# A change to a kernel

A Trainium2 kernel in raw Bass. Each change is traced through the code before it is run; then its result is given, and at the end why.

## The inputs

The reference program's inputs, by name, type and shape:

~~~text
x: float32 [6250, 512]
src: int32 [100000]
dst: int32 [100000]
L0_gnn_W1: float32 [512, 256]
L0_gnn_b1: float32 [256]
L0_gnn_W2: float32 [256, 512]
L0_gnn_b2: float32 [512]
L0_mix_kqv_w: float32 [512, 1536]
L0_mix_kqv_b: float32 [1536]
L0_mix_proj_w: float32 [512, 512]
L0_mix_proj_b: float32 [512]
L0_mix_n1_g: float32 [512]
L0_mix_n1_b: float32 [512]
L0_mix_n2_g: float32 [512]
L0_mix_n2_b: float32 [512]
L0_mix_mlp_w1: float32 [512, 512]
L0_mix_mlp_b1: float32 [512]
L0_mix_mlp_w2: float32 [512, 512]
L0_mix_mlp_b2: float32 [512]
L0_mix_w: float32 [256, 512]
L0_ffn_fc1_w: float32 [256, 512]
L0_ffn_fc1_b: float32 [256]
L0_ffn_fc2_w: float32 [256, 256]
L0_ffn_fc2_b: float32 [256]
~~~

## The kernel

This version passes the check below. Parts that the changes do not touch are left out, as marked.

~~~python
from contextlib import ExitStack
import numpy as np
import concourse.bass as bass
from concourse import mybir
F32, F32R, F16, I32, U16 = mybir.dt.float32, mybir.dt.float32r, mybir.dt.float16, mybir.dt.int32, mybir.dt.uint16
ALU, ACT = mybir.AluOpType, mybir.ActivationFunctionType
N, D, E = 6250, 512, 100000
P, NT = 125, 50
STEPS = NT // 2
HID, M, HL = 256, 256, 256
KC, KH = D // 128, HID // 128
RW = HID + 1
EDGE_ROWS, EDGE_COLS = P, E // P
COLS = 1024
PAIRS = E // 256 + NT
BP = 4
BATCHES = PAIRS // BP
RING = 3 * BP
# ... lines 19 to 25 stand in the diff
SORT = [(level, bit) for level in range(1, 18) for bit in reversed(range(level))]
def sort_ops(i):
    return sum((4 if bit == level - 1 and level < 17 else 2) + turned(k) for k, (level, bit) in enumerate(SORT[:i]))
# ... lines 29 to 35 stand in the diff
        end = at + 1
        while end < len(SORT) and end - at < per_step and not turned(end):
            end += 1
# ... lines 39 to 45 stand in the diff
    turn, second, between = 8, [10] * STEPS, 8
    start, third, lag = turn + sum(second) + between, [], 1
# ... lines 48 to 59 left out
class Step:
    def __init__(self, phase, u):
# ... lines 62 to 68 stand in the diff
def build_program(nc, d):
    ctx = ExitStack()
    with ctx:
        def sb(name, words, dt=F32):
            return ctx.enter_context(nc.sbuf_tensor("sb_" + name, [128, words], dt))
        def new_sem(name):
            return ctx.enter_context(nc.semaphore("s_" + name))
        events, counters = {}, []
        def sem(name):
            counters.append(new_sem(name))
            return counters[-1]
        def ev(name):
            if name not in events:
                events[name] = new_sem("ev_" + name)
# ... lines 83 to 96 stand in the diff
        sb("others", STEP_WORDS + CONST_WORDS - 2 * XT_WORDS)
        LATE = WEIGHTS[:, 0:LATE_WORDS]
        EDGE = WEIGHTS[:, LATE_WORDS:LATE_WORDS + EDGE_WORDS]
        ATT = WEIGHTS[:, LATE_WORDS + EDGE_WORDS:]
        def carver(region):
            at = [0]
            def take(*shape, dt=F32):
                n = int(np.prod(shape))
                words = n if dt in (F32, I32) else (n + 1) // 2
                v = region[:, at[0]:at[0] + words]
                at[0] += (words + 7) // 8 * 8
                assert at[0] <= region.shape[1] + 7, (at[0], region.shape)
                if dt is not F32:
                    v = v.bitcast(dt)
                    if dt is F16:
                        v = v[:, 0:n]
                if len(shape) == 2:
                    v = v.rearrange("p (a b) -> p a b", b=shape[1])
                elif len(shape) == 3:
                    v = v.rearrange("p (a b c) -> p a b c", b=shape[1], c=shape[2])
                return v
# ... lines 118 to 124 stand in the diff
        raw_a = carver(ATT)
        k_raw, kt_raw, folded_k = raw_a(KC, D), raw_a(KC, D), raw_a(KC, M)
        at_start = carver(ACC)
        at_start(6000)
        gnn1_raw = at_start(KC, HID)
        src_i, dst_i, src_row = at_start(EDGE_COLS, dt=I32), at_start(EDGE_COLS, dt=I32), at_start(EDGE_COLS)
        lane_row, src_key = at_start(EDGE_COLS), at_start(EDGE_COLS, dt=I32)
        at_turn = carver(ATT[:, 0:ATT_WORDS // 2])
        dst_f, src_f, pick = at_turn(COLS), at_turn(COLS), at_turn(4, PAIRS)
        key_bits = at_turn(COLS, dt=I32)
# ... lines 135 to 142 stand in the diff
        edge = carver(EDGE)
        keys = [edge(COLS), edge(COLS)]
        last_bits, last_tile, within = edge(4, dt=I32), edge(4), edge(4, NT)
        in_edge = carver(EDGE)
        iota_g, past = in_edge(PAIRS), in_edge(PAIRS, dt=F16)
# ... lines 148 to 151 left out
        ident = const(128)
        pmat = const(KH, D)
        b1_bc, bv_bc, bvp_bc, mb2_bc, b2_bc, fb2_bc = (
            const(HID), const(D), const(D), const(D), const(D), const(HL))
        bk_bc, bkw_bc, bq_bc, bqw_bc = pmat[:, 0], pmat[:, 1, 0:M], mb2_bc, b2_bc[:, 0:M]
        gram_k, gram_q, half_k, half_q = (pmat[:, 1, M + 8 * i:M + 8 * i + 4] for i in range(4))
# ... lines 158 to 160 left out
        n1g, n1b, n2g, n2b = const(KC), const(KC), const(KC), const(KC)
        kqb, m1b, f1b, mean_w = const(2 * KC), const(KC), const(2), const(128)
        iota_p = const(P)
        pair_off = const(PAIRS, dt=I32)
        sum_x, nmean, ssq = const(NT), const(NT), const(NT)
        s1, s12, sinv12, nm12, tmp_a, tmp_b = (const(NT) for _ in range(6))
# ... lines 167 to 169 left out
        after_tile, end_g, part4 = const(1), const(1), const(4)
        ks_bc = const(M)
        zero_row = const(M)
        mvs, tiny, quiet, pool_tiny = const(2, 2), const(1), const(2), const(2)
        s1_ = carver(STEP)
        s1_(2, KC, 2 * P)
        xt = s1_(2, KC, 2 * P)
        xh, xl = (v[:, :].rearrange("p (s c r) -> p s c r", s=2, c=KC) for v in (XH, XL))
        x_in = s1_(2, 2, D)
# ... lines 179 to 187 stand in the diff
        s3_ = carver(STEP)
        x3, y3, h3, gT3 = s3_(2, 2, D), s3_(2, 2, D), s3_(2, D), s3_(KC, 2 * P)
# ... lines 190 to 196 left out
        bank = [ctx.enter_context(nc.psum_tensor(f"bank{i}", [128, 512], F32)) for i in range(6)]
        BA, BB, BC, BD, BE, BF = bank
        turn_bank = ctx.enter_context(nc.psum_tensor("turn_bank", [128, COLS], F32))
        BG, BH = turn_bank[:, 0:512], turn_bank[:, 512:1024]
# ... lines 201 to 203 left out
        table = nc.dram_tensor("hidden_rows", [N, RW], F32).ap()
        y_d = nc.dram_tensor("y_rows", [N, D], F32).ap()
        z_d = nc.dram_tensor("z_rows", [N, D], F32).ap()
        chunks = lambda t: t.rearrange("(c p) n -> p c n", p=128)
        kqv = chunks(d["L0_mix_kqv_w"])
        col = lambda t: t.rearrange("(c p) -> p c", p=128)
        all_engines = sem("phase_end")
# ... lines 211 to 226 stand in the diff
            "h_rows", "h_transposed", "hT", "features", "features_copied", "r_read", "r_rows", "kp_added",
            "hk_products", "q_scaled", "q_transposed", "qT", "y_products", "y_read", "z_sums", "z_rows",
            "mlp2_products", "one_hots", "group_products", "groups_added", "x_high"))
        a_tr, a_t, a_mm = sem("acc_transposed"), sem("accT"), sem("w2_products")
        y_ok = pair("y_rows")
        with_b2, x1_ok, var_ok, rs_ok, llr, ll_tr, ll_t, f1, gl, f2, dl, xu, o_ok = (sem(n) for n in (
            "z_with_b2", "x1_rows", "x1_variances", "x1_inverse_roots", "ll_rows", "ll_transposed", "llT", "fc1",
            "gelu", "fc2", "delta", "x1_scaled", "out_rows"))
        def phase_end(eng, n):
            eng.drain().then_inc(all_engines, 1)
            eng.wait_ge(all_engines, 4 * n + 1)
        ev_fc = sem("fc_in")
        dve_self, pool_self = sem("dve_self"), sem("pool_self")
        dve_own = [sem(f"dve_own{i}") for i in range(4)]
# ... lines 241 to 262 stand in the diff
            table_v = rows(table)
# ... lines 264 to 275 stand in the diff
                sp.wait_ge(w_mm, t.g * 2 + 3)
                load_xt(passes[t.n + 2])
# ... lines 278 to 283 stand in the diff
            for t in each_step(2):
                if t.u + 2 < STEPS:
                    sp.wait_ge(v_mm, t.u + 2)
                    load_xt(passes[t.n + 2])
                store_y(t)
            sp.wait_ge(v_mm, STEPS + 1)
# ... lines 290 to 331 left out
            for t, s in ((mb2_bc, "L0_mix_mlp_b2"), (b2_bc, "L0_gnn_b2")):
                sp.dma_start(t[:, :], d[s].partition_broadcast(128)).then_inc(rows_in, 16)
            sp.dma_start(interp, chunks(d["c_interp"])).then_inc(ev_fc, 16)
            sp.dma_start(fc1_t, chunks(d["fc1_t"])).then_inc(ev_fc, 16)
            for v in range(LAST):
                late_io(v)
            for k in range(3):
# ... lines 339 to 355 stand in the diff
                inst.then_inc(pool_self, 1)
                pool.wait_ge(pool_self, pool_n[0] + 1)
            pool.memset(neg_half[:, :], -0.5)
            pool_seq(pool.memset(pos_half[:, :], 0.5))
            def row_scales(t):
                cols = slice(t.u * 2, t.u * 2 + 2)
                pool.wait_ge(st_sq, t.u + 2)
                pool.tensor_scalar(var4[0:P, 0], ssq[0:P, cols], 1.0 / D, EPS1, ALU.mult, ALU.add)
                pool_seq(pool.tensor_scalar(var4[0:P, 1], ssq[0:P, cols], (1.0 + EPS2) / D, EPS1 * EPS2, ALU.mult, ALU.add))
                pool.tensor_tensor(s1[0:P, cols], var4[0:P, 0], neg_half[0:P, :], ALU.pow)
# ... lines 366 to 380 stand in the diff
            pool.wait_ge(ev("rows_listed"), 1)
# ... lines 382 to 394 stand in the diff
            def roots(t):
                pool.wait_ge(var_ok, t.u + 2)
                pool.tensor_tensor(rs[0:P, t.s], ve[0:P, t.s], neg_half[0:P, :], ALU.pow).then_inc(rs_ok, 1)
            for v in range(LAST):
                gathers(TURN + sum(SECOND) + BETWEEN + sum(THIRD[:v]) + RING)
                if 0 <= v - LAG + 1 < STEPS:
                    roots(each_step(0)[v - LAG + 1])
        @block.tensor
# ... lines 403 to 409 stand in the diff
                return mm
            def bias_row(row, raw):
# ... lines 412 to 419 stand in the diff
                    for k in range(KC):
                        pe.matmul(cols[:, c:c + 1], raw[:, k, c * 128:(c + 1) * 128], n1b[:, k:k + 1],
                                  start=k == 0, stop=k == KC - 1)
                for c in range(KC):
                    for k in range(KC):
                        mm = pe.matmul(folds[c // 2][:, (c % 2) * M:(c % 2 + 1) * M], raw_t[:, k, c * 128:(c + 1) * 128],
                                       wt[:, k, :], start=k == 0, stop=k == KC - 1)
                mm.then_inc(ev(name + "_raw"), 1)
            def means(name, raw, folded, bias, wt, banks):
                pe.wait_ge(ev(name + "_gained"), 1)
                mean(banks[0], raw, D)
                mean(banks[1], folded, M)
                for k in range(KC):
                    mm = pe.matmul(banks[2][:, 0:M], bias[:, k, :], wt[:, k, :], start=k == 0, stop=k == KC - 1)
                mm.then_inc(ev(name + "_mean"), 1)
            def next_step(t):
                return Step(t.phase, t.u + 1)
            def product(bk, t, m, parts, off, n):
                rhs = lambda h, c: parts[:, h, c, off:off + n].bitcast(F32R)
                for c in range(KC):
                    high, low = (v[:, t.b, c, m * P:(m + 1) * P].bitcast(F32R) for v in (xh, xl))
                    pe.matmul(bk, high, rhs(0, c), start=c == 0, stop=False)
# ... lines 442 to 483 stand in the diff
                    mm = pe.transpose(turn_bank[:, b * 128:(b + 1) * 128], keys[i % 2][:, b * 128:(b + 1) * 128], ident[:, :])
                mm.then_inc(sort_tr, 1)
            def turn_for(part):
                if part < len(SORT_PARTS) and turned(SORT_PARTS[part][0]):
                    turn_keys(SORT_PARTS[part][0])
            def sort_part(u):
# ... lines 490 to 494 left out
                elif u == SORTED + 2:
                    pe.wait_ge(ev("past"), 1)
                    pe.matmul(BH[:, 0:PAIRS], ones_h[0:NT, :], past[0:NT, :], start=True, stop=True).then_inc(ev("pe_tiles"), 1)
# ... lines 498 to 505 left out
            def phase1(t, last):
                k_products(t, 1)
                turn_for(2 * t.u)
# ... lines 509 to 514 stand in the diff
                    for m in (0, 1):
                        mm = pe.matmul((BC, BD)[k // 2][:, (k % 2) * M:(k % 2 + 1) * M],
# ... lines 517 to 523 stand in the diff
            for bk in (BC, BD):
                mm = pe.matmul(bk[:, :], zero_row[0:1, 0:128], zero_row[0:1, :].unsqueeze(1).to_broadcast([1, 2, M]), start=False, stop=True)
            mm.then_inc(ev("pe_hk"), 1)
            pe.wait_ge(kadd, STEPS + 1)
            pe.wait_ge(w_ok, STEPS * 2 + 1)
# ... lines 529 to 531 left out
            def q_products(t, m):
                if m == 0:
                    pe.wait_ge(split, t.n + 2)
                    pe.wait_ge(w_ok, t.g * 2 + 1)
                pe.wait_ge(sq, t.g * 2 + 1)
                product((BA, BG)[m][0:P, :], t, m, w2_parts, WQ, D).then_inc(k_mm, 1)
                product(BB[0:P, m * M:(m + 1) * M], t, m, w2_parts, WQW, M).then_inc(w_mm, 1)
            group_at = [0]
            def groups(count):
                for n in range(group_at[0], group_at[0] + count):
                    if n % BP == 0:
                        pe.wait_ge(hits, n // BP + 2)
                    pe.wait_ge(gathered[n % RING], 32 * (n // RING + 1))
                    if n >= 2:
# ... lines 546 to 552 stand in the diff
                banks, some = (BC, BD), SECOND[t.u] // 5
# ... lines 554 to 562 left out
                mm.then_inc(v_mm, 1)
# ... lines 564 to 587 left out
            for c in range(KC):
                bk = (BC, BD)[c // 2][:, (c % 2) * M:(c % 2 + 1) * M]
# ... lines 590 to 627 left out
            def features(t, i):
                bk = (BA, BB)[i]
# ... lines 630 to 721 left out
        def _(act):
            act.wait_ge(ev("counters_set"), 1)
            act.wait_ge(ev("consts"), 1)
            def stats(t):
                act.wait_ge(x_ld[t.b], t.loads * 16 + 17)
                act.wait_ge(st_sq, t.u + 1)
                for i in (0, 1):
                    act.activation(stat_junk[0:P, i], x_in[0:P, t.b, i], ACT.Copy,
                                   accum_out=sum_x[0:P, bass.ds(t.u * 2 + i, 1)]).then_inc(st_sum, 1)
                act.wait_ge(st_sum, t.u * 2 + 3)
                act.activation(nmean[0:P, bass.ds(t.u * 2, 2)], sum_x[0:P, bass.ds(t.u * 2, 2)], ACT.Copy,
                               scale=-1.0 / D).then_inc(st_mean, 1)
                act.wait_ge(st_mean, t.u + 2)
                for i in (0, 1):
                    mm = act.activation(stat_junk[0:P, i], x_in[0:P, t.b, i], ACT.Square, bias=nmean[0:P, bass.ds(t.u * 2 + i, 1)],
                                        accum_out=ssq[0:P, bass.ds(t.u * 2 + i, 1)])
                mm.then_inc(st_sq, 1)
            def copy_hT(t, dst):
                for i, bk in ((0, BF), (1, BG)):
                    act.wait_ge(tr, t.g * 2 + i + 2)
                    act.copy(dst[:, t.s, 2 * i:2 * i + 2, :].rearrange("p a b -> p (a b)"), bk[:, 0:500]).then_inc(h_t, 1)
            def exps(t, banks, used):
                for m in (0, 1):
                    act.wait_ge(k_mm, t.g * 2 + m + 2)
                    act.activation(kk[0:P, m], banks[m][0:P, :], ACT.Square, scale=s12[0:P, t.u * 2 + m:t.u * 2 + m + 1],
                                   accum_out=hsq[0:P, m:m + 1]).then_inc(sq, 1)
                act.wait_ge(sq, t.g * 2 + 3)
                act.activation(nxd[0:P, :], hsq[0:P, :], ACT.Copy, scale=-0.5).then_inc(nx, 1)
                act.wait_ge(nx, t.g + 2)
                used(t)
                for m in (0, 1):
                    act.wait_ge(w_ok, t.g * 2 + m + 2)
                    act.activation(kp[0:P, m], kw[0:P, m], ACT.Exp, bias=nxd[0:P, m:m + 1]).then_inc(ex, 1)
            def next_step(t):
                return Step(t.phase, t.u + 1)
            def high_parts(t, used, value):
# ... lines 758 to 782 stand in the diff
                        mm = act.copy(w2_parts[:, 0, :, off:off + n].bitcast(F32R), raw)
                    mm.then_inc(ev("qv_high"), 1)
            def phase2(t, last):
                exps(t, (BA, BG), lambda t: act.wait_ge(qn, t.u + 1))
                act.wait_ge(qt, t.u + 2)
                act.wait_ge(y_mm, t.u + 1)
                act.copy(qpT.rearrange("p a b -> p (a b)"), BF[:, 0:500]).then_inc(qtc, 1)
# ... lines 790 to 807 left out
            def copy_accT(t):
                act.wait_ge(a_tr, t.u + 2)
                act.wait_ge(a_mm, t.u + 1)
                act.copy(accT.rearrange("p a b -> p (a b)"), BF[:, 0:500]).then_inc(a_t, 1)
            def copy_llT(t):
                act.wait_ge(ll_tr, t.u + 2)
                act.wait_ge(f1, t.u + 1)
                act.copy(llT.rearrange("p a b -> p (a b)"), BC[:, 0:2 * P]).then_inc(ll_t, 1)
# ... lines 816 to 831 left out
            for v in range(LAST):
# ... lines 833 to 847 left out
                if a == 2:
                    act.wait_ge(ev("pe_fc1"), 1)
                    act.activation(fc1e.rearrange("p a b -> p (a b)"), BC[:, :], ACT.Copy, scale=0.5).then_inc(ev("a_fc1"), 1)
# ... lines 851 to 853 left out
        def _(dve):
            dve.wait_ge(ev("counters_set"), 1)
            n_self = [0]
            def seq(inst):
                n_self[0] += 1
                inst.then_inc(dve_self, 1)
                dve.wait_ge(dve_self, n_self[0] + 1)
# ... lines 861 to 902 left out
            def sort_stage(i):
# ... lines 904 to 906 left out
                dve.wait_ge(sort_ok, sort_n[0] + 1)
                a_at, b_at, target = keys[i % 2], keys[i % 2], keys[(i + 1) % 2]
                if turned(i):
# ... lines 910 to 912 left out
                    dve.wait_ge(sort_ok, sort_n[0] + 1)
# ... lines 914 to 923 left out
            def sort_stages(first, last):
                for i in range(first, last):
                    sort_stage(i)
# ... lines 927 to 929 left out
            def split_parts(raw, parts, off, n):
                high, low = (parts[:, h, :, off:off + n] for h in (0, 1))
                seq(dve.tensor_copy(high.bitcast(F32R), raw))
                seq(dve.tensor_tensor(low.bitcast(F32R), raw, high, ALU.subtract))
            def centre(raw, bk, n):
                seq(dve.tensor_tensor(raw, raw, bk[:, 0:n].unsqueeze(1).to_broadcast([128, KC, n]), ALU.subtract))
            def gain(raw):
                for k in range(KC):
                    mm = dve.tensor_scalar(raw[:, k, :], raw[:, k, :], n1g[:, k:k + 1], None, ALU.mult)
                return mm
            def low_parts(t):
                dve.wait_ge(x_high, t.n + 2)
                dve.tensor_tensor(xl[:, t.b].bitcast(F32R), xt[:, t.b], xh[:, t.b], ALU.subtract).then_inc(split, 1)
            def gains(name, raw, folded, bias, row, kq_cols, cols, row_bank, folds):
                dve.wait_ge(ev(name + "_raw"), 1)
                dve.tensor_tensor(row[:, :], row[:, :], row_bank[:, :], ALU.add)
                seq(dve.tensor_tensor(kq_cols, kq_cols, cols[:, 0:KC], ALU.add))
                for k in range(KC):
                    dve.tensor_copy(bias[:, k, :], kq_cols[:, k:k + 1].to_broadcast([128, 128]))
                for c in range(KC):
                    dve.tensor_scalar(folded[:, c, :], folds[c // 2][:, (c % 2) * M:(c % 2 + 1) * M],
                                      n1g[:, c:c + 1], None, ALU.mult)
                seq(gain(raw))
                dve.drain().then_inc(ev(name + "_gained"), 1)
            def centre_with_bias(name, raw, folded, row, w_row, gram, half, unused, banks):
                dve.wait_ge(ev(name + "_mean"), 1)
                centre(raw, banks[0], D)
                for k in range(KC):
                    mm = dve.scalar_tensor_tensor(out=unused[:, k], in0=raw[:, k, :], scalar=1.0, in1=row[:, :],
                                                  op0=ALU.mult, op1=ALU.mult, accum_out=gram[:, k:k + 1])
                seq(mm)
                seq(dve.scalar_tensor_tensor(out=unused[:, 0], in0=row[:, :], scalar=-0.5, in1=row[:, :],
                                             op0=ALU.mult, op1=ALU.mult, accum_out=half[:, 0:1]))
                dve.tensor_scalar(w_row[:, :], banks[2][:, 0:M], half[:, 0:1], None, ALU.add)
                for k in range(KC):
# ... lines 965 to 1016 stand in the diff
                def start(self, t):
                    self.t, self.n = t, 0
                def __call__(self, inst):
                    self.n += 1
                    inst.then_inc(self.sem, 1)
                def wait(self):
                    dve.wait_ge(self.sem, self.t.u * self.per + self.n + 1)
            def next_step(t):
                return Step(t.phase, t.u + 1)
            def split_x(t, used, value, own):
                dve.wait_ge(xt_ld[t.b], t.loads * 16 + 17)
                dve.wait_ge(used, value + 1)
                own(dve.tensor_copy(xh[:, t.b].bitcast(F32R), xt[:, t.b]))
                own.wait()
                dve.tensor_tensor(xl[:, t.b].bitcast(F32R), xt[:, t.b], xh[:, t.b], ALU.subtract).then_inc(split, 1)
            def kqw_rows(t, m, bk, row, ready):
                dve.wait_ge(w_mm, t.g * 2 + ready + 1)
                dve.wait_ge(ex, t.g * 2 + 1)
                dve.scalar_tensor_tensor(out=kw[0:P, m], in0=bk, scalar=s12[0:P, t.u * 2 + m:t.u * 2 + m + 1],
                                         in1=row[0:P, :], op0=ALU.mult, op1=ALU.add).then_inc(w_ok, 1)
            own1 = Chain(dve_own[0], 1)
            class Once:
                def __call__(self, inst):
# ... lines 1040 to 1046 stand in the diff
                    last_keys = sorted_keys.bitcast(I32).rearrange("p (q c) -> p q c", c=256)[:, :, 255]
                    ts(last_bits, last_keys, SRC_BITS + 7, ALU.logical_shift_right)
# ... lines 1049 to 1056 left out
                elif u == SORTED + 1:
                    dve.wait_ge(ev("pe_ends"), 1)
                    seq(dve.tensor_tensor(end_g[0:NT, :], BG[0:NT, 0:1], after_tile[0:NT, :], ALU.add))
                    dve.wait_ge(iota_in, 16)
                    dve.tensor_scalar(past[0:NT, :], iota_g[0:NT, :], end_g[0:NT, 0:1], None, ALU.is_ge).then_inc(ev("past"), 1)
                elif u == SORTED + 2:
# ... lines 1063 to 1069 left out
                    dve.drain().then_inc(ev("picks"), 1)
# ... lines 1071 to 1075 left out
                elif u == SORTED + 4:
                    dve.wait_ge(ev("pe_lanes"), 1)
                    for h, bk in ((0, BG), (1, BH)):
                        mm = dve.tensor_tensor(lane_of[:, :, h], bk[:, 0:PAIRS], tile_at, ALU.add)
                    seq(mm)
                    dve.drain().then_inc(ev("rows_listed"), 1)
# ... lines 1082 to 1095 stand in the diff
                dve.tensor_tensor(kps[0:P], kps[0:P], kp[0:P], ALU.add).then_inc(kadd, 1)
                sort_part(2 * t.u + 1)
# ... lines 1098 to 1105 left out
            def add_groups(count):
                for n in range(added[0], added[0] + count):
# ... lines 1108 to 1115 left out
                    dst = ACC[0:P, bass.ds(offs[n], RW)]
                    dve.tensor_tensor(dst, dst, (BE, BH)[n % 2][0:P, 0:RW], ALU.add).then_inc(g_add, 1)
# ... lines 1118 to 1120 left out
            dve.wait_ge(w_mm, STEPS * 2 + 1)
# ... lines 1122 to 1128 left out
            dve.drain().then_inc(ev("hk"), 1)
# ... lines 1130 to 1135 left out
            dve.drain().then_inc(ev("qv_split"), 1)
# ... lines 1137 to 1154 left out
            dve.drain().then_inc(ev("kptv"), 1)
# ... lines 1156 to 1159 left out
            dve.drain().then_inc(ev("pmat"), 1)
# ... lines 1161 to 1307 left out
def shape_constants():
    k = np.arange(128)
    c = {
        "after_tile": (k + 1).astype(np.float32)[:, None],
        "part4": (4 * k[:, None] + np.arange(4)).astype(np.float32),
        "iota_g": np.tile(np.arange(PAIRS, dtype=np.float32), (128, 1)),
        "iota_p": np.tile(np.arange(P, dtype=np.float32), (128, 1)),
# ... lines 1315 to 1342 left out
~~~

## The check

Each version is built for the chip and then run in the instruction-level simulator with its race detector on. The run must end, and the outputs must be finite and agree with the reference within bounds. A version can fail by a data race, a semaphore race, a deadlock, NaN or inf, wrong values, a read of memory that it has not written, or a refusal by the build. The simulator fills memory that was never written with NaN and refuses most reads of bytes that still belong to an earlier tile.

## Change 1, to the kernel above

~~~diff
--- before.py
+++ after.py
@@ -19,7 +19,7 @@
 DST_BITS, SRC_BITS = 13, 13
 KEY_BASE, BLANK_TILE = 1024, 60
 ROUND = 12582912.0
-WK, WKW = 0, D
+WK, WR, WKW = 0, D, D + HID
 WQ, WV, WQW = 0, D, 2 * D
 EPS1, EPS2, EPS_ATTN = 1e-5, 1e-3, 1e-8
 assert PAIRS % BP == 0 and EDGE_ROWS * EDGE_COLS == E
@@ -29,7 +29,7 @@
 def turned(i):
     level, bit = SORT[i]
     return level >= 10 and bit in (level - 1, 6)
-PRESORT = 26
+PRESORT = 15
 def sort_schedule(per_step):
     at, chunks = PRESORT, []
     while at < len(SORT):
@@ -39,7 +39,7 @@
         chunks.append((at, end))
         at = end
     return chunks
-SORT_PARTS = sort_schedule(4)
+SORT_PARTS = sort_schedule(5)
 SORTED = (len(SORT_PARTS) + 1) // 2
 assert SORTED <= STEPS - 6
 def pair_counts():
@@ -62,7 +62,7 @@
         self.phase, self.u = phase, u
         self.j, self.s = u // 2, u % 2
         self.g = u + STEPS * max(0, phase - 1)
-        self.n = u + STEPS * phase
+        self.n = self.g
         self.b, self.loads = self.n % 2, self.n // 2
 def each_step(phase):
     return [Step(phase, u) for u in range(STEPS)]
@@ -83,14 +83,12 @@
             return events[name]
         ACC = sb("acc", NT * RW)
         STEP_WORDS, CONST_WORDS = 12736, 6600
-        W1K_WORDS, WR_WORDS = 2 * KC * (D + M), 2 * KC * HID + 8
-        EDGE_WORDS, LATE_WORDS, ATT_WORDS = 2560, W1K_WORDS + WR_WORDS, 2 * KC * (2 * D + M)
+        EDGE_WORDS, LATE_WORDS, ATT_WORDS = 2560, 2 * KC * (D + HID + M), 2 * KC * (2 * D + M)
         with ExitStack() as shared:
             WEIGHTS, STEP, CONST = (shared.enter_context(nc.sbuf_tensor("sb_" + name, [128, words], F32)) for name, words in (
                 ("weights", LATE_WORDS + EDGE_WORDS + ATT_WORDS), ("step", STEP_WORDS), ("const", CONST_WORDS)))
         XT_WORDS = 2 * KC * 2 * P
-        W1_PARTS = sb("w1_parts", W1K_WORDS)
-        WR_PARTS = sb("wr_parts", WR_WORDS)
+        W1_PARTS = sb("w1_parts", LATE_WORDS)
         sb("edge_part", EDGE_WORDS)
         W2_PARTS = sb("w2_parts", ATT_WORDS)
         XH, XL = sb("x_high", XT_WORDS), sb("x_low", XT_WORDS)
@@ -118,7 +116,6 @@
             return take
         acc = ACC[:, :].rearrange("p (t f) -> p t f", f=RW)
         w1_parts = W1_PARTS[:, :].rearrange("p (h c n) -> p h c n", h=2, c=KC)
-        wr_parts = WR_PARTS[:, 0:2 * KC * HID].rearrange("p (h c n) -> p h c n", h=2, c=KC)
         w2_parts = W2_PARTS[:, :].rearrange("p (h c n) -> p h c n", h=2, c=KC)
         w2_raw = ATT[:, ATT_WORDS // 2:].rearrange("p (c n) -> p c n", c=KC)
         q_raw, v_raw, folded_q = w2_raw[:, :, WQ:WQ + D], w2_raw[:, :, WV:WV + D], w2_raw[:, :, WQW:WQW + M]
@@ -135,8 +132,7 @@
         tile_at = key_bits[:, 0:PAIRS].bitcast(F32)
         in_groups = carver(LATE)
         hit = [in_groups(2 * BP, P), in_groups(2 * BP, P)]
-        last_slots, first_slots = in_groups(2 * RING - 8, RW), carver(LATE[:, W1K_WORDS:])(8, RW)
-        slot = lambda n, h: (first_slots[:, n % RING * 2 + h] if n % RING < 4 else last_slots[:, n % RING * 2 + h - 8])
+        ring = in_groups(2 * RING, RW)
         late = carver(ATT)
         mlp1_w, mlp2_w = late(KC, D), late(KC, D)
         gnn2_w, fc1e, fc2_w, hT3 = late(KH, D), late(2, HL), late(2, HL), late(2, KC, 2 * P)
@@ -179,9 +175,10 @@
         y_out = x_in
         kk, kw, kp, kpn, kps = s1_(2, D), s1_(2, M), s1_(2, M), s1_(2, M), s1_(2, M)
         hsq, nxd, den, rden = s1_(2), s1_(2), s1_(2), s1_(2)
-        qpT, stat_junk, proj_w = s1_(KH, 2 * P), s1_(2, D), s1_(KC, D)
-        rt, junk, qt_raw = kp, kps, proj_w
+        rt, stat_junk, proj_w = s1_(2, HID), s1_(2, D), s1_(KC, D)
+        junk, qt_raw = kps, proj_w
         words = lambda v: v.rearrange("p a b -> p (a b)")
+        qpT = words(rt)[:, 0:KH * 2 * P].rearrange("p (c r) -> p c r", c=KH)
         wt = words(kk).rearrange("p (c n) -> p c n", c=KC)
         vb4, vb_k, vb_q = (words(v).rearrange("p (c n) -> p c n", c=KC) for v in (kw, kpn, kps))
         hk, kptv = x_in[:, 0].rearrange("p a (b c) -> p (a b) c", c=M), x_in[:, 1].rearrange("p a (b c) -> p (a b) c", c=M)
@@ -211,16 +208,16 @@
         pair = lambda name: [sem(name + "0"), sem(name + "1")]
         e_in, c_in, proj_in, late_in, rows_in = (sem(n) for n in (
             "edges_in", "sort_consts_in", "proj_in", "late_in", "late_rows_in"))
-        r_in, w_in, w2_in, v_in, iota_in = (new_sem(n) for n in (
-            "r_weights_in", "k_weights_in", "q_weights_in", "v_weights_in", "slot_numbers_in"))
+        gnn_in, r_in, w_in, w2_in, v_in, iota_in = (new_sem(n) for n in (
+            "r_weights_in", "norm_weights_in", "k_weights_in", "q_weights_in", "v_weights_in", "slot_numbers_in"))
         x_ld, xt_ld, x3_ld, y_ld = (pair(n) for n in ("x_in", "xT_in", "x3_in", "y_in"))
         r_st, y_st, z_st = (sem("r_stored"), *(pair(n) for n in ("y_stored", "z_stored")))
         z_ld, o_st = ([sem(f"{n}{k}") for k in range(3)] for n in ("z_in", "out_stored"))
         gathered = [new_sem(f"gathered{k}") for k in range(RING)]
         st_sum, st_mean, st_sq, scaled = (sem(n) for n in ("stat_sums", "stat_means", "stat_squares", "row_scales"))
         sort_ok, sort_tr = sem("sort_exchanges"), sem("keys_transposed")
-        split, r_mm, k_mm, w_mm, w_ok, sq, ex, nx, v_mm, kpn_ok = (sem(n) for n in (
-            "x_split", "r_products", "kq_products", "kqw_products", "kqw_rows", "kq_squared", "exps",
+        split, k_mm, w_mm, w_ok, sq, ex, nx, v_mm, kpn_ok = (sem(n) for n in (
+            "x_split", "kq_products", "kqw_products", "kqw_rows", "kq_squared", "exps",
             "square_sums", "v_products", "kp_scaled"))
         (h_rows, tr, h_t, feat, feat_c, r_up, r_ok, kadd, hk_mm, qn, qt, qtc,
          y_mm, y_read, zadd, z_ok, m_mm, hits, g_mm, g_add, x_high) = (sem(n) for n in (
@@ -241,22 +238,23 @@
         block = ctx.enter_context(nc.Block())
         @block.sync
         def _(sp):
-            for c in counters:
-                sp.sem_inc(c, 1)
-            sp.sem_inc(ev("counters_set"), 1)
-            sp.dma_start(src_i[0:P], d["src"].rearrange("(p j) -> p j", p=P)).then_inc(e_in, 16)
-            sp.dma_start(dst_i[0:P], d["dst"].rearrange("(p j) -> p j", p=P)).then_inc(e_in, 16)
-            for t, s in ((ident, "ident"), (iota_p, "iota_p"), (after_tile, "after_tile"), (part4, "part4")):
-                sp.dma_start(t[:, :], d["c_" + s]).then_inc(c_in, 16)
             def load_rows(t):
                 sp.dma_start(x_in[0:P, t.b], x_d[:, t.u * 2:t.u * 2 + 2, :]).then_inc(x_ld[t.b], 16)
             def load_xt(t):
                 sp.dma_start(xt[:, t.b].rearrange("p a b -> p (a b)"),
                              d["x_t"][:, t.u * (KC * 2 * P):(t.u + 1) * (KC * 2 * P)]).then_inc(xt_ld[t.b], 16)
-            passes = [t for phase in range(3) for t in each_step(phase)]
-            for t in passes[0:2]:
-                load_xt(t)
-                load_rows(t)
+            passes = each_step(1) + each_step(2)
+            load_xt(passes[0])
+            sp.dma_start(src_i[0:P], d["src"].rearrange("(p j) -> p j", p=P)).then_inc(e_in, 16)
+            sp.dma_start(dst_i[0:P], d["dst"].rearrange("(p j) -> p j", p=P)).then_inc(e_in, 16)
+            for c in counters:
+                sp.sem_inc(c, 1)
+            sp.sem_inc(ev("counters_set"), 1)
+            load_rows(passes[0])
+            load_xt(passes[1])
+            load_rows(passes[1])
+            for t, s in ((ident, "ident"), (iota_p, "iota_p"), (after_tile, "after_tile"), (part4, "part4")):
+                sp.dma_start(t[:, :], d["c_" + s]).then_inc(c_in, 16)
             for t, s in ((fb2_bc, d["L0_ffn_fc2_b"].partition_broadcast(128)), (n2g, col(d["L0_mix_n2_g"])),
                          (n2b, col(d["L0_mix_n2_b"])), (m1b, col(d["L0_mix_mlp_b1"])), (f1b, col(d["L0_ffn_fc1_b"]))):
                 sp.dma_start(t[:], s, allow_slow_non_contiguous=True).then_inc(rows_in, 16)
@@ -264,12 +262,6 @@
             def store_r(t):
                 sp.wait_ge(r_ok, t.u + 2)
                 sp.dma_start(table_v[:, t.u * 2:t.u * 2 + 2, :], acc[0:P, t.u * 2:t.u * 2 + 2, :]).then_inc(r_st, 16)
-            for t in each_step(0):
-                sp.wait_ge(r_mm, t.u + 2)
-                load_xt(passes[t.n + 2])
-                sp.wait_ge(st_sq, t.u + 2)
-                load_rows(passes[t.n + 2])
-                store_r(t)
             sp.wait_ge(ev("q_raw"), 1)
             sp.dma_start(proj_w, chunks(d["L0_mix_proj_w"])).then_inc(proj_in, 16)
             for t in each_step(1):
@@ -278,6 +270,7 @@
                 if t.u + 2 < STEPS:
                     sp.wait_ge(hk_mm, t.u + 2)
                     load_rows(passes[t.n + 2])
+                store_r(t)
             def store_y(t):
                 sp.wait_ge(y_ok[t.s], t.j + 2)
                 sp.dma_start(rows(y_d)[:, t.u * 2:t.u * 2 + 2, :], y_out[0:P, t.s]).then_inc(y_st[t.s], 16)
@@ -339,17 +332,22 @@
                 sp.wait_ge(o_st[k], 16 * len(range(k, STEPS, 3)) + 1)
         @block.gpsimd
         def _(pool):
-            pool.wait_ge(ev("counters_set"), 1)
             blank = float(np.array((KEY_BASE + BLANK_TILE) << (SRC_BITS + 7) | 127 << DST_BITS, np.int32).view(np.float32))
-            for odd, value in ((0, blank), (1, -blank)):
-                pool.memset(keys[0].rearrange("p (h c) -> p h c", c=2)[:, :, odd], value).then_inc(ev("blanks"), 1)
             def loads(done, pairs):
                 for t, s in pairs:
                     pool.dma_start(t, s, allow_slow_non_contiguous=True).then_inc(done, 16)
-            loads(r_in, ((gnn1_raw, chunks(d["L0_gnn_W1"])), (n1b, col(d["L0_mix_n1_b"])), (n1g, col(d["L0_mix_n1_g"])),
-                         (b1_bc, d["L0_gnn_b1"].partition_broadcast(128))))
+            loads(gnn_in, ((gnn1_raw, chunks(d["L0_gnn_W1"])),))
+            loads(r_in, ((b1_bc, d["L0_gnn_b1"].partition_broadcast(128)), (n1b, col(d["L0_mix_n1_b"])),
+                         (n1g, col(d["L0_mix_n1_g"]))))
+            pool.wait_ge(ev("counters_set"), 1)
+            for odd, value in ((0, blank), (1, -blank)):
+                pool.memset(keys[0].rearrange("p (h c) -> p h c", c=2)[:, :, odd], value).then_inc(ev("blanks"), 1)
             loads(w_in, ((k_raw, kqv[:, :, 0:D]), (kt_raw, chunks(d["kq_t"][0:D, :])), (wt, chunks(d["w_t"])),
                          (kqb, col(d["L0_mix_kqv_b"][0:2 * D])), (bk_bc, d["L0_mix_kqv_b"][0:D].partition_broadcast(128))))
+            loads(w2_in, ((q_raw, kqv[:, :, D:2 * D]), (qt_raw, chunks(d["kq_t"][D:2 * D, :])),
+                          (bq_bc, d["L0_mix_kqv_b"][D:2 * D].partition_broadcast(128))))
+            loads(v_in, ((v_raw, kqv[:, :, 2 * D:3 * D]), (bv_bc, d["L0_mix_kqv_b"][2 * D:3 * D].partition_broadcast(128)),
+                         (bvp_bc, d["L0_mix_proj_b"].partition_broadcast(128))))
             pool_n = [0]
             def pool_seq(inst):
                 pool_n[0] += 1
@@ -366,15 +364,8 @@
                 pool.tensor_tensor(sinv12[0:P, cols], var4[0:P, 1], pos_half[0:P, :], ALU.pow)
                 pool.tensor_tensor(s12[0:P, cols], var4[0:P, 1], neg_half[0:P, :], ALU.pow).then_inc(scaled, 1)
                 pool.wait_ge(scaled, t.u + 2)
-            for t in each_step(0):
+            for t in each_step(1):
                 row_scales(t)
-                if t.u == 1:
-                    loads(w2_in, ((q_raw, kqv[:, :, D:2 * D]), (qt_raw, chunks(d["kq_t"][D:2 * D, :])),
-                                  (bq_bc, d["L0_mix_kqv_b"][D:2 * D].partition_broadcast(128))))
-                if t.u == 3:
-                    loads(v_in, ((v_raw, kqv[:, :, 2 * D:3 * D]),
-                                 (bv_bc, d["L0_mix_kqv_b"][2 * D:3 * D].partition_broadcast(128)),
-                                 (bvp_bc, d["L0_mix_proj_b"].partition_broadcast(128))))
             pool.wait_ge(sort_ok, sort_ops(len(SORT)) + 1)
             pool.dma_start(iota_g, d["c_iota_g"]).then_inc(iota_in, 16)
             pool.wait_ge(r_st, 16 * STEPS + 1)
@@ -382,13 +373,13 @@
             issued = [0]
             def gathers(end):
                 for n in range(issued[0], min(end, PAIRS)):
-                    if n == 4:
+                    if n == 0:
                         pool.wait_ge(w_mm, STEPS * 2 + 1)
                     if n >= RING:
                         pool.wait_ge(g_mm, n - RING + 2)
                     for h in (0, 1):
                         pool.indirect_dma_start(
-                            out=slot(n, h), out_offset=None, in_=table,
+                            out=ring[:, n % RING * 2 + h], out_offset=None, in_=table,
                             in_offset=bass.IndirectOffsetOnAxis(ap=row_of[:, n, h:h + 1], axis=0)
                             ).then_inc(gathered[n % RING], 16)
                 issued[0] = max(issued[0], min(end, PAIRS))
@@ -403,7 +394,6 @@
         def _(pe):
             pe.wait_ge(ev("counters_set"), 1)
             pe.wait_ge(ev("consts"), 1)
-            pe.wait_ge(c_in, 4 * 16 + 1)
             def mean(bk, raw, n):
                 for k in range(KC):
                     mm = pe.matmul(bk[:, 0:n], mean_w[:, :], raw[:, k, 0:n], start=k == 0, stop=k == KC - 1)
@@ -412,8 +402,8 @@
                 for k in range(KC):
                     mm = pe.matmul(row[:, :], vb4[:, k, :], raw[:, k, :], start=k == 0, stop=k == KC - 1)
                 return mm
-            pe.wait_ge(r_in, 4 * 16)
-            mean(BC, gnn1_raw, HID).then_inc(ev("gnn1_mean"), 1)
+            pe.wait_ge(gnn_in, 16)
+            mean(BA, gnn1_raw, HID).then_inc(ev("gnn1_mean"), 1)
             def raw_products(name, raw, raw_t, wt, cols, row, folds):
                 bias_row(row, raw)
                 for c in range(KC):
@@ -442,42 +432,32 @@
                     pe.matmul(bk, high, rhs(1, c), start=False, stop=False)
                     mm = pe.matmul(bk, low, rhs(0, c), start=False, stop=c == KC - 1)
                 return mm
-            def r_products(t):
-                pe.wait_ge(split, t.n + 2)
-                pe.wait_ge(r_up, max(0, t.u - 1) * 2 + 1)
-                for m in (0, 1):
-                    mm = product((BA, BB)[t.u % 2][0:P, m * HID:(m + 1) * HID], t, m, wr_parts, 0, HID)
-                mm.then_inc(r_mm, 1)
+            pe.wait_ge(w_in, 5 * 16)
+            pe.wait_ge(ev("bias_in"), 1)
+            raw_products("k", k_raw, kt_raw, wt, BC, BD, (BE, BF))
+            pe.wait_ge(w2_in, 3 * 16)
             pe.wait_ge(ev("gnn1_split"), 1)
-            for t in each_step(0):
-                r_products(t)
-                if t.u == 1:
-                    pe.wait_ge(w_in, 5 * 16)
-                    pe.wait_ge(ev("bias_in"), 1)
-                    raw_products("k", k_raw, kt_raw, wt, BC, BD, (BE, BF))
-                if t.u == 5:
-                    means("k", k_raw, folded_k, vb_k, wt, (BE, BF, BC))
-                if t.u == 9:
-                    pe.wait_ge(w2_in, 3 * 16)
-                    pe.wait_ge(ev("k_split"), 1)
-                    raw_products("q", q_raw, qt_raw, wt, BC, BD, (BE, BF))
-                if t.u == 11:
-                    pe.wait_ge(v_in, 3 * 16)
-                    bias_row(BG, v_raw).then_inc(ev("v_raw"), 1)
-                if t.u == 14:
-                    means("q", q_raw, folded_q, vb_q, wt, (BE, BF, BC))
-                    pe.wait_ge(ev("v_gained"), 1)
-                    mean(BH, v_raw, D).then_inc(ev("v_mean"), 1)
-            pe.wait_ge(ev("qv_centred"), 1)
-            for bk in (BC, BD):
-                pe.matmul(bk[:, :], zero_row[0:1, 0:128], zero_row[0:1, :].unsqueeze(1).to_broadcast([1, 2, M]), start=True, stop=False)
+            raw_products("q", q_raw, qt_raw, wt, BG, BH, (BA, BB))
+            means("k", k_raw, folded_k, vb_k, wt, (BE, BF, BD))
+            pe.wait_ge(v_in, 3 * 16)
+            bias_row(BC, v_raw).then_inc(ev("v_raw"), 1)
+            means("q", q_raw, folded_q, vb_q, wt, (BG, BH[:, 0:M], BH[:, M:2 * M]))
+            pe.wait_ge(ev("v_gained"), 1)
+            mean(BC, v_raw, D).then_inc(ev("v_mean"), 1)
+            pe.wait_ge(ev("k_split"), 1)
+            def open_sums():
+                pe.wait_ge(ev("qv_centred"), 1)
+                for bk in (BC, BD):
+                    pe.matmul(bk[:, :], zero_row[0:1, 0:128], zero_row[0:1, :].unsqueeze(1).to_broadcast([1, 2, M]),
+                              start=True, stop=False)
             def k_products(t, m):
                 if m == 0:
                     pe.wait_ge(split, t.n + 2)
                 pe.wait_ge(sq, t.g * 2 + 1)
                 product((BA, BE)[m][0:P, :], t, m, w1_parts, WK, D).then_inc(k_mm, 1)
                 pe.wait_ge(w_ok, t.g * 2 + 1)
-                product((BB, BF)[m][0:P, 0:M], t, m, w1_parts, WKW, M).then_inc(w_mm, 1)
+                pe.wait_ge(r_up, t.u * 2 + 1)
+                product((BB, BF)[m][0:P, :], t, m, w1_parts, WR, HID + M).then_inc(w_mm, 1)
             def turn_keys(i):
                 pe.wait_ge(sort_ok, sort_ops(i) + 1)
                 for b in range(8):
@@ -509,6 +489,9 @@
                 sort_part(t.u)
                 if not last:
                     k_products(next_step(t), 0)
+                turn_for(2 * t.u + 1)
+                if t.u == 0:
+                    open_sums()
                 pe.wait_ge(x_ld[t.b], t.loads * 16 + 17)
                 pe.wait_ge(kpn_ok, t.u + 2)
                 for k in range(KC):
@@ -517,7 +500,7 @@
                                        x_in[0:P, t.b, m, k * 128:(k + 1) * 128], kpn[0:P, m, :],
                                        start=False, stop=False)
                 mm.then_inc(hk_mm, 1)
-                turn_for(2 * t.u + 1)
+            pe.wait_ge(c_in, 4 * 16 + 1)
             k_products(Step(1, 0), 0)
             for t in each_step(1):
                 phase1(t, t.u == STEPS - 1)
@@ -546,7 +529,7 @@
                         pe.wait_ge(g_add, n)
                     for h in (0, 1):
                         mm = pe.matmul((BE, BH)[n % 2][0:P, 0:RW], hit[n // BP % 2][:, n % BP * 2 + h, :],
-                                       slot(n, h), start=h == 0, stop=h == 1)
+                                       ring[:, n % RING * 2 + h], start=h == 0, stop=h == 1)
                     mm.then_inc(g_mm, 1)
                 group_at[0] += count
             def phase2(t, last):
@@ -758,25 +741,23 @@
                 act.wait_ge(xt_ld[t.b], t.loads * 16 + 17)
                 act.wait_ge(used, value + 1)
                 act.copy(xh[:, t.b].bitcast(F32R), xt[:, t.b]).then_inc(x_high, 1)
-            high_parts(Step(0, 0), r_mm, 0)
-            stats(Step(0, 0))
-            for t in each_step(0):
-                if t.u + 1 < STEPS:
-                    high_parts(next_step(t), r_mm, t.u)
-                    stats(next_step(t))
-                act.wait_ge(r_up, t.u * 2 + 3)
-                act.activation(acc[0:P, t.u * 2:t.u * 2 + 2, 0:HID], rt[0:P], ACT.Relu).then_inc(r_ok, 1)
-            act.wait_ge(scaled, STEPS + 1)
-            high_parts(Step(1, 0), r_mm, STEPS - 1)
+            high_parts(Step(1, 0), w_mm, 0)
+            stats(Step(1, 0))
+            stats(Step(1, 1))
             for t in each_step(1):
                 if t.u + 1 < STEPS:
-                    high_parts(next_step(t), *((r_mm, STEPS) if t.u == 0 else (w_mm, t.u * 2)))
+                    high_parts(next_step(t), w_mm, t.u * 2)
+                act.wait_ge(scaled, t.u + 2)
                 exps(t, (BA, BE), lambda t: act.wait_ge(kadd, t.u + 1))
                 act.wait_ge(ex, t.g * 2 + 3)
                 act.wait_ge(hk_mm, t.u + 1)
                 for m in (0, 1):
                     mm = act.activation(kpn[0:P, m], kp[0:P, m], ACT.Copy, scale=s12[0:P, t.u * 2 + m:t.u * 2 + m + 1])
                 mm.then_inc(kpn_ok, 1)
+                act.wait_ge(r_up, t.u * 2 + 3)
+                act.activation(acc[0:P, t.u * 2:t.u * 2 + 2, 0:HID], rt[0:P], ACT.Relu).then_inc(r_ok, 1)
+                if 0 < t.u < STEPS - 1:
+                    stats(next_step(t))
                 if t.u == SORTED + 5:
                     act.wait_ge(ev("rows_listed"), 1)
                     for raw, off, n in ((v_raw, WV, D), (q_raw, WQ, D), (folded_q, WQW, M)):
@@ -965,52 +946,38 @@
                     mm = dve.scalar_tensor_tensor(out=folded[:, k, :], in0=folded[:, k, :], scalar=gram[:, k:k + 1],
                                                   in1=banks[1][:, 0:M], op0=ALU.subtract, op1=ALU.subtract)
                 seq(mm)
-            dve.wait_ge(r_in, 4 * 16)
+            dve.wait_ge(r_in, 3 * 16)
             for k in range(KC):
                 dve.tensor_copy(vb4[:, k, :], n1b[:, k:k + 1].to_broadcast([128, 128]))
             dve.drain().then_inc(ev("bias_in"), 1)
+            sort_stages(0, 3)
             dve.wait_ge(ev("gnn1_mean"), 1)
-            centre(gnn1_raw, BC, HID)
-            split_parts(gnn1_raw, wr_parts, 0, HID)
+            centre(gnn1_raw, BA, HID)
+            split_parts(gnn1_raw, w1_parts, WR, HID)
             seq(dve.memset(acc[0:P, :, HID:RW], 1.0))
             dve.drain().then_inc(ev("gnn1_split"), 1)
-            low_parts(Step(0, 0))
-            w1_unused = LATE[:, 0:KC * D].rearrange("p (c n) -> p c n", c=KC)
+            sort_stages(3, 8)
+            gains("k", k_raw, folded_k, vb_k, bk_bc, kqb[:, 0:KC], BC, BD, (BE, BF))
+            sort_stages(8, 13)
+            gains("q", q_raw, folded_q, vb_q, bq_bc, kqb[:, KC:2 * KC], BG, BH, (BA, BB))
+            dve.wait_ge(ev("v_raw"), 1)
+            seq(dve.tensor_tensor(bv_bc[:, :], bv_bc[:, :], BC[:, :], ALU.add))
+            dve.tensor_tensor(bvp_bc[:, :], bvp_bc[:, :], bv_bc[:, :], ALU.add)
+            seq(gain(v_raw))
+            dve.drain().then_inc(ev("v_gained"), 1)
+            low_parts(Step(1, 0))
+            w1_unused = LATE.rearrange("p (h c n) -> p h c n", h=2, c=KC)[:, 0, :, WK:WK + D]
             w2_unused = ATT[:, 0:KC * D].rearrange("p (c n) -> p c n", c=KC)
-            sort_stages(0, 2)
-            for t in each_step(0):
-                if t.u + 1 < STEPS:
-                    low_parts(Step(0, t.u + 1))
-                if 0 < t.u:
-                    sort_stages(1 + t.u, 2 + t.u)
-                if t.u == 3:
-                    gains("k", k_raw, folded_k, vb_k, bk_bc, kqb[:, 0:KC], BC, BD, (BE, BF))
-                elif t.u == 7:
-                    centre_with_bias("k", k_raw, folded_k, bk_bc, bkw_bc, gram_k, half_k, w1_unused, (BE, BF, BC))
-                    split_parts(k_raw, w1_parts, WK, D)
-                    split_parts(folded_k, w1_parts, WKW, M)
-                    dve.drain().then_inc(ev("k_split"), 1)
-                elif t.u == 11:
-                    gains("q", q_raw, folded_q, vb_q, bq_bc, kqb[:, KC:2 * KC], BC, BD, (BE, BF))
-                elif t.u == 13:
-                    dve.wait_ge(ev("v_raw"), 1)
-                    seq(dve.tensor_tensor(bv_bc[:, :], bv_bc[:, :], BG[:, :], ALU.add))
-                    dve.tensor_tensor(bvp_bc[:, :], bvp_bc[:, :], bv_bc[:, :], ALU.add)
-                    seq(gain(v_raw))
-                    dve.drain().then_inc(ev("v_gained"), 1)
-                elif t.u == 16:
-                    centre_with_bias("q", q_raw, folded_q, bq_bc, bqw_bc, gram_q, half_q, w2_unused, (BE, BF, BC))
-                    dve.wait_ge(ev("v_mean"), 1)
-                    centre(v_raw, BH, D)
-                    dve.drain().then_inc(ev("qv_centred"), 1)
-                dve.wait_ge(r_mm, t.u + 2)
-                dve.wait_ge(scaled, t.u + 2)
-                dve.wait_ge(r_ok, t.u + 1)
-                for m in (0, 1):
-                    dve.scalar_tensor_tensor(out=rt[0:P, m], in0=(BA, BB)[t.u % 2][0:P, m * HID:(m + 1) * HID],
-                                             scalar=s1[0:P, t.u * 2 + m:t.u * 2 + m + 1],
-                                             in1=b1_bc[0:P, :], op0=ALU.mult, op1=ALU.add).then_inc(r_up, 1)
-            assert PRESORT == 1 + STEPS
+            centre_with_bias("k", k_raw, folded_k, bk_bc, bkw_bc, gram_k, half_k, w1_unused, (BE, BF, BD))
+            split_parts(k_raw, w1_parts, WK, D)
+            split_parts(folded_k, w1_parts, WKW, M)
+            dve.drain().then_inc(ev("k_split"), 1)
+            sort_stages(13, PRESORT)
+            def q_and_v():
+                centre_with_bias("q", q_raw, folded_q, bq_bc, bqw_bc, gram_q, half_q, w2_unused, (BG, BH[:, 0:M], BH[:, M:2 * M]))
+                dve.wait_ge(ev("v_mean"), 1)
+                centre(v_raw, BC, D)
+                dve.drain().then_inc(ev("qv_centred"), 1)
             class Chain:
                 def __init__(self, s, per):
                     self.sem, self.per = s, per
@@ -1040,7 +1007,6 @@
                     seq(inst)
                 def wait(self):
                     pass
-            seq(dve.memset(kps[0:P], 0.0))
             def rank_part(u):
                 if u == SORTED:
                     dve.wait_ge(sort_ok, sort_n[0] + 1)
@@ -1082,14 +1048,19 @@
             def sort_part(part):
                 if part < len(SORT_PARTS):
                     sort_stages(*SORT_PARTS[part])
-            dve.wait_ge(x_high, STEPS + 2)
-            low_parts(Step(1, 0))
             for t in each_step(1):
                 own1.start(t)
+                if t.u == 0:
+                    q_and_v()
+                    seq(dve.memset(kps[0:P], 0.0))
                 if t.u + 1 < STEPS:
                     low_parts(next_step(t))
-                for m in (0, 1):
-                    kqw_rows(t, m, (BB, BF)[m][0:P, 0:M], bkw_bc, m + 1)
+                dve.wait_ge(scaled, t.u + 2)
+                for m in (0, 1):
+                    kqw_rows(t, m, (BB, BF)[m][0:P, HID:HID + M], bkw_bc, m + 1)
+                    dve.wait_ge(r_ok, t.u + 1)
+                    dve.scalar_tensor_tensor(out=rt[0:P, m], in0=(BB, BF)[m][0:P, 0:HID], scalar=s1[0:P, t.u * 2 + m:t.u * 2 + m + 1],
+                                             in1=b1_bc[0:P, :], op0=ALU.mult, op1=ALU.add).then_inc(r_up, 1)
                 sort_part(2 * t.u)
                 dve.wait_ge(ex, t.g * 2 + 3)
                 dve.wait_ge(kadd, t.u + 1)
~~~

### Trace

1. Hunks in order.
 - Constants: `WR` added, `WKW` = 768, `PRESORT` 15, `sort_schedule(5)`, `self.n = self.g`.
 - Memory: `wr_parts` gone, `LATE_WORDS` 8192, one `ring` in LATE, `qpT` laid over a new `rt`.
 - Semaphores: `gnn_in` added, `r_mm` dropped.
 - SP: some DMAs precede the counter increments, phase 0 loop gone, `store_r` in phase 1.
 - Pool: loads reordered, `row_scales` in phase 1, gather wait at `n == 0`.
 - PE: `c_in` wait moved, weight folding up front in banks BA–BH, R and KW products joined, `open_sums`, `turn_for` moved.
 - ACT and DVE: phase 0 work merged into phase 1.

2. Space. The old 6144+2056 = 8200 words become 8·1024 = 8192, so LATE shrinks. `in_groups` takes 1000+1000+24·257 = 8168 of 8192. STEP: 2000+2000+2048+1024+4·512+32+512+1024+2048 = 12736, exactly `STEP_WORDS`. `qpT` needs 500 of the 512 words of `rt`. All carvers fit.

3. Sort schedule. Stages 15..45 give 6 chunks. Levels 10, 11 and 12 give 3 each, and levels 13 to 17 give 4 each, so 6+9+20 = 35 chunks. `SORTED` = 18, and the assertion asks for at most 19. `SORTED + 5` = 23 is still a step, so `rows_listed` and `qv_high` are reached. The first `turned` stage is 45, part 6, step 3.

4. Does a DMA before `sp.sem_inc(c, 1)` spoil a wait? `xt_ld[0]` gets 16 from the DMA and 1 from SP; the wait is `t.loads * 16 + 17` = 17, which needs both in either order. `e_in` receives two DMAs plus 1; its wait is left out. The next load on `xt_ld[0]` waits for `w_mm`. `gnn_in` and `r_in` are `new_sem`, outside `counters`, and are awaited at their full 16 and 48. The Trainium skill requires the full 16 per DMA, and these waits ask for it.

5. `n = g` runs 0..24 in phase 1 and 25..49 in phase 2. `passes[t.n + 2]` at (1,24) is entry 26, phase 2 step 1; at (2,22) it is 49. `split` rises once per step, and `x_high` once per step of phase 1, so `t.n + 2` stays their count. `x_ld` is loaded for phase 1 only, with loads = u//2, which agrees. Slot parity alternates across the phase boundary.

6. Removed `r_in` wait on PE: who orders `n1b` for `raw_products`? PE waits for `bias_in`, which DVE raises after `r_in, 3 * 16`. `b1_bc` and `n1g` are read by DVE after that same wait. The moved `c_in` wait still precedes every transpose that uses `ident`. The writers of `mean_w` and `zero_row` are left out.

7. PSUM in the set-up.
 - BA holds the gnn1 mean; the q folds in BA, BB come after `gnn1_split`.
 - k uses BC, BD, BE, BF; `means("k")` into BE, BF, BD waits for `k_gained`.
 - The v bias goes to BC after that; v mean follows `v_gained`.
 - `means("q")` into BG and the halves of BH waits for `q_gained`.
 The two groups in BH run one after the other, and the Trainium skill's PSUM page says a first matmul clears bits, not data, so the finished half survives. `k_products` touches BE, BF after `k_split`, and BA, BB after `q_gained`.

8. Can `open_sums` or a turn overwrite q or v means unread? BC and BD open after `qv_centred`, raised after `centre(v_raw, BC, D)`; BD was read before `k_split`. BG and BH are next written by a turn, in step 3 at the earliest, once DVE's later sort stages are counted in `sort_ok`.

9. Set-up deadlock. DVE: gnn1_split, gains k, gains q, v_gained, low_parts, k_split. PE: k raw, q raw, k mean, v raw, q mean, v mean, `k_split` wait. Each DVE wait names a PE event that needs only earlier DVE events. `low_parts(Step(1, 0))` needs ACT's `high_parts`, whose `w_mm` bound is 1. No cycle.

10. Step 0 of phase 1. PE issues `k_products` for m=0, with sq, w_ok and r_up at 1, then m=1, then step 1 m=0, which needs split 3, sq 3, w_ok 3, r_up 3. DVE: `q_and_v`, whose PE inputs are issued already, then low_parts of step 1, then both `kqw_rows` and both `rt`. `r_ok` bound is 1. These release PE, which then reaches `open_sums` and hk. ACT's exps need kadd 1 and later w_ok 2 and 3. All are met.

11. Middle step u=12. BB rewritten for u=13 needs w_ok 27 and r_up 27: both DVE readers of BB and BF have finished. `rt` at u=12 waits r_ok 13, the relu of u=11. ACT's relu waits r_up 27. `turn_for(25)` now precedes hk; it needs DVE's `sort_part(24)`, which follows `rt` and waits for no turn. DVE's later `sort_part(25)` waits on a turn that no longer needs hk. No cycle.

12. Removed `st_sq` wait before `load_rows`: can a load overwrite `x_in` during the squares? The load for u+2 waits `hk_mm, t.u + 2`; hk waits `kpn_ok`; ACT reaches that after `scaled, t.u + 2`, which Pool raises after `st_sq`. Closed. `stats` for 2..24 run at the ends of steps 1..23, with 0 and 1 before the loop, so all 25 exist. `stats(2)` needs SP's load after hk of step 0; SP's `store_r(0)` comes only after that load and needs only r_ok 2.

13. Aliases. `wt` lies on `kk`: ACT writes `kk` after `k_mm`, from a PE product issued after the q means, and the Trainium skill says matmuls complete in program order. `vb4` on `kw` is written after `w_mm`; `vb_q` on `kps` is cleared after `q_mean`; `vb_k` on `kpn` is written after `k_mm` too. `xl` shares `xt` bytes; reloads wait for w_mm 2u+3. `proj_w` reloads over `qt_raw` after `q_raw`. `w2_unused` covers dead `k_raw` after `k_split`.

14. `w1_unused` now strides the h=0, columns 0..511 part of LATE, so the R columns 512..767 written earlier survive; `split_parts` then fills K. The joined product has 512 columns, one bank, the limit. DVE reads R at 0:256 and KW at 256:512, matching `WR` then `WKW`. Each new vector instruction has one PSUM tensor input, as the skill allows.

15. Late use of LATE. Gathers wait for `w_mm` 51 at n=0, before any ring slot is written over `w1_parts`; DVE awaits 51 as well before the phase 2 work. `store_r` reads the ones column after r_ok, reached through DVE's r_up, later than its memset. Key-building lines are left out but still precede that memset in DVE order.

16. Last step u=24: no next product, SP loads `passes[26]` after w_mm 51, r_st reaches 401 as Pool awaits. `qpT` over `rt` is written by ACT after its own last relu read.

17. Forecast: no printed line leads to a fault. The riskiest new access is the joined product rewriting BB and BF while DVE takes two results from them; `pe.wait_ge(r_up, t.u * 2 + 1)` beside the `w_ok` wait closes it. Residual risk lies in the omitted lines.

Verdict before the run: it passes the check (chance of passing: 83 in 100).

### Result

The version deadlocked.

~~~text
DeadlockException: Deadlock detected!
simulate(): machine quiescent with 16 timeline(s) still parked — deadlock:
  Core 0: PL waits for ACT, ACT waits for DVE, DVE waits for PL.
  Core 0: PL is stuck at I-900 (TensorScalarPtr, k
~~~

## Trying a fix

The message, cut after "TensorScalarPtr, k", has PL waiting for ACT, ACT for DVE and DVE for PL. The first PL instruction of that kind in `row_scales(t)` waits for `st_sq`. `stats(next_step(t))` now runs at the end of ACT's steps, so scales for step 24 need ACT's step 23. Pool sends `iota_g` only after all 25 calls, yet DVE at `u == SORTED + 1` = 19 waits for `iota_in` 16. ACT's step 20 then lacks DVE's results, so `stats` of step 21 never comes and Pool likely stops in `row_scales` of 21; the call of `rank_part` is left out. The changed place of ACT's `stats(next_step(t))` sets it off. A repair can send `iota_g` after the sort but before DVE's wait. Right after the scales of `SORTED - 1` suffices and keeps the `sort_ok` wait.

~~~diff
--- before.py
+++ after.py
@@ -367,6 +367,7 @@
             for t in each_step(1):
                 row_scales(t)
-            pool.wait_ge(sort_ok, sort_ops(len(SORT)) + 1)
-            pool.dma_start(iota_g, d["c_iota_g"]).then_inc(iota_in, 16)
+                if t.u == SORTED - 1:
+                    pool.wait_ge(sort_ok, sort_ops(len(SORT)) + 1)
+                    pool.dma_start(iota_g, d["c_iota_g"]).then_inc(iota_in, 16)
             pool.wait_ge(r_st, 16 * STEPS + 1)
             pool.wait_ge(ev("rows_listed"), 1)
~~~

The last sort part, 34, runs in DVE's step 17 = `SORTED - 1`, which needs scales only up to 17, and those precede the new wait. Pool is then free for step 18, and the DMA is sent before DVE's wait at 19. `iota_g` still overwrites key space only after the whole sort, so no new overlap arises. The risk is a second fault, in the end of phase 1 or phase 2, that the deadlock hid. Chance of passing: 80 in 100.

The patched version passed the check.

The pass confirms that moving the `iota_g` DMA into Pool's loop breaks the ring; the patched version was not run on a chip. It cures the fault, since the old place waited for trips that could not come. It adds one order: the scales of step 18 now wait for the whole sort. Right after the scales of `SORTED` would also do. The step at which Pool stopped rests partly on the left-out call of `rank_part`.

## Why change 1 failed

The rule: Pool issues its instructions in program order, so a DMA written after a loop waits for every trip of it, and no wait inside the phase may depend on that DMA if a later trip depends on the waiter. Before the change, `for t in each_step(0)` finished all of Pool's trips in phase 0, which protected these lines. The Trainium skill lists an unsatisfiable set of waits as a hang cause, so a chip would hang too (not run).

The trace in hindsight. No step visited `pool.dma_start(iota_g, d["c_iota_g"]).then_inc(iota_in, 16)`, a context line right under the edited loop, nor its printed waiter `dve.wait_ge(iota_in, 16)`. Step 3 computed `SORTED` = 18 and looked at `SORTED + 5`, but not at what DVE awaits at `SORTED + 1`. Its inference that `rows_listed` and `qv_high` are reached is false for the failing version, since DVE stops before the branch that raises `rows_listed`.

Step 12 said of the stats that "all 25 exist"; that counts instructions and assumes that ACT reaches them. Setting step 19 beside Pool's 25 trips would have shown the ring.

Step 11's "No cycle" covered only step u=12, before the branch that hangs. Step 16's claim that `r_st` reaches 401 is false for the failing version, because the late stores never happen. Step 17's forecast that no printed line leads to a fault is false too. The space, sort-chunk and `passes` counts in steps 2, 3 and 5 recount correctly.

To carry over. When a per-step loop moves into a later phase, take every instruction that follows it on the same in-order queue and ask whether another engine awaits that instruction inside the phase, before the loop can end.
